# A change to a kernel

A Trainium2 kernel in raw Bass. Each change is traced through the code before it is run; then its result is given, and at the end why.

## The inputs

From the reference program:

~~~python
kernel_name = 'mk_gnn_preln_d4_gnn_r8_89e4c9'
~~~

The reference program's inputs, by name, type and shape:

~~~text
x: float32 [512, 512]
src: int32 [8704]
dst: int32 [8704]
edge_attr_64: float32 [8704, 64]
L0_gnn_Wq: float32 [512, 512]
L0_gnn_bq: float32 [512]
L0_gnn_Wk: float32 [512, 512]
L0_gnn_bk: float32 [512]
L0_gnn_Wv: float32 [512, 512]
L0_gnn_bv: float32 [512]
L0_gnn_Wo: float32 [512, 512]
L0_gnn_bo: float32 [512]
L0_gnn_W1: float32 [512, 1024]
L0_gnn_b1: float32 [1024]
L0_gnn_W2: float32 [1024, 512]
L0_gnn_b2: float32 [512]
L0_gnn_g1: float32 [512]
L0_gnn_be1: float32 [512]
L0_gnn_g2: float32 [512]
L0_gnn_be2: float32 [512]
L1_gnn_W1: float32 [1088, 512]
L1_gnn_b1: float32 [512]
L1_gnn_W2: float32 [512, 512]
L1_gnn_b2: float32 [512]
L1_gnn_W3: float32 [1024, 512]
L1_gnn_b3: float32 [512]
L1_gnn_W4: float32 [512, 512]
L1_gnn_b4: float32 [512]
L1_gnn_gamma: float32 [512]
L1_gnn_beta: float32 [512]
L2_gnn_W1: float32 [512, 16]
L2_gnn_b1: float32 [16]
L2_gnn_W2: float32 [16, 512]
L2_gnn_b2: float32 [512]
L3_gnn_Ws: float32 [3, 576, 512]
L3_gnn_bs: float32 [3, 512]
L3_gnn_gammas: float32 [3, 512]
L3_gnn_betas: float32 [3, 512]
~~~

## The kernel

This version passes the check below. Parts that the changes do not touch are left out, as marked.

~~~python
from contextlib import ExitStack
import concourse.bass as bass
from concourse import mybir
def gnn_stack_kernel(nc, ins, out):
    f32, f32r, bf16, i32 = mybir.dt.float32, mybir.dt.float32r, mybir.dt.bfloat16, mybir.dt.int32
    ALU, ACT, AX = mybir.AluOpType, mybir.ActivationFunctionType, mybir.AxisListType
    N, D = ins["x"].shape
    E, DE = ins["edge_attr_64"].shape
    P = 128
    NT = N // P
    T = E // P
    HEADS = 8
    HD = D // HEADS
    FT = ins["L0_gnn_W1"].shape[1] // P
    DH = ins["L2_gnn_W1"].shape[1]
    LAYERS = ins["L3_gnn_Ws"].shape[0]
    EPS = 1e-5
    SHIFT = 6
    WIN = 1 << SHIFT
    HALF = N // 2
    TOP = 1e8
    QUADS = T // 4
    assert N == D == 512 and T % 8 == 4 and 2 * DE == P and FT == 2 * NT
    ctx = ExitStack()
    with ctx:
        def sb(name, shape, dt=f32, to=ctx):
            return to.enter_context(nc.sbuf_tensor(name, shape, dt))
        src_table = nc.dram_tensor("src_table", (N, D), f32, kind="Internal").ap()
        dst_table = nc.dram_tensor("dst_table", (N, D), f32, kind="Internal").ap()
        eaT_dram = nc.dram_tensor("eaT_dram", (P, E), f32, kind="Internal").ap()
# ... lines 31 to 45 left out
        h = sb("h", [P, NT, D])
        hT = sb("hT", [P, NT, N])
        CT = sb("CT", [P, NT, N])
        EAT = sb("EAT", [DE + 1, N])
# ... lines 50 to 58 left out
        WA = sb("WA", [P, 8, NT * D])
# ... lines 60 to 71 left out
        a2 = sb("a2", [DH, N])
        wx_flat = WA[:, 5:8, :].rearrange("p l w -> p (l w)")
        e_raw = WA[:, 5:8, :].rearrange("p l w -> p (l w)")[:, 0:T * DE].rearrange("p (t d) -> p t d", d=DE)
        G = WA[:, 0:2, :].rearrange("p s (j d) -> p (s j) d", d=D)
        we_flat = WA[0:DE + 1, 3, :]
        def slot(k):
            return WA[:, k, :].rearrange("p (t d) -> p t d", d=D)
        with ExitStack() as a:
            y = sb("y", [P, NT, D], to=a)
            mask = sb("mask", [P, NT, N], to=a)
            qT = sb("qT", [P, NT, N], to=a)
            kT = sb("kT", [P, NT, N], to=a)
            v = sb("v", [P, NT, D], to=a)
            S = sb("S", [P, 2, HEADS, HALF], to=a)
            smx = sb("smx", [P, HALF], to=a)
            ssm = sb("ssm", [P, 2, HALF], to=a)
        S3 = (S[:, 0], S[:, 1], WA[:, 0, :].rearrange("p (h n) -> p h n", n=HALF))
        unmask = hT
        ea_sums = y[:, 0, :]
        w1c_raw = mask[:, 0, :]
        b2_raw = mask[0:33, 1, :]
        with ExitStack() as a:
            sb("sums_below", [P, NT * D], to=a)
            eaT_out = sb("eaT_out", [P, T * P], to=a)
            idx_i = sb("idx_i", [T, 2, P], i32, to=a)
            idx_f = sb("idx_f", [T, 2, P], to=a)
            e_split = sb("e_split", [P, 4, P], f32r, to=a)
            oh_src = sb("oh_src", [P, 2, N], f32r, to=a)
            oh_cnt = sb("oh_cnt", [P, 2, N], f32r, to=a)
        with ExitStack() as a:
            h_hi = sb("h_hi", [P, 2, NT, 2 * P], f32r, to=a)
            h_lo = sb("h_lo", [P, 2, NT, 2 * P], f32r, to=a)
            eaT = sb("eaT", [P, 2, 2 * P], f32r, to=a)
            eA = sb("eA", [P, 2, D], to=a)
            uA = sb("uA", [P, 2, D], to=a)
            mA = sb("mA", [P, 2, D], to=a)
            eB = sb("eB", [P, 2, D], to=a)
            uB = sb("uB", [P, 2, D], to=a)
            mB = sb("mB", [P, 4, D], to=a)
            oh = sb("oh", [P, 4, N], to=a)
        banks = ctx.enter_context(nc.psum_tensor("banks", [P, 8, 512], f32))
        bank = [banks[:, i, :] for i in range(8)]
        s = {name: ctx.enter_context(nc.semaphore(name)) for name in """
            consts ident_done idx_in idx_float idx_T idx_taken win_range win_value win_shift win_row
            x_in wq_in wk_in wv_in wo_in f1_in f2_in bcol_in
            rows_in
            w1a_in w1b_in w2_in w3_in w4_in wx_in affine_in we_in l2_in b2_in w1c_in
            rows1_in
            ea_in0 ea_in1 ea_in2 ea_in3 ea_hi ea_lo src_hot dst_hot counted ea_evac ea_out
            counts ct_taken cT_ready mask_ready unmask_ready deg_ready deg_taken dlog_done dinv_ready
            ln_stats ln_mv ln_log ln_rstd ln_nb h_ready hT_ready hT_taken
            qkv_ready qkv_taken w2hi_done w2lo_done w1chi_done w1clo_done b2_done
            s_ready s_masked s_max s_sub s_exp s_sum s_log s_rec att_ready av_done av_ready av_taken
            eat_ready eat_taken hb_done wo_ready y1_ready y_scaled hb2_done ff1_ready ff1_taken ff2_ready y2_ready
            x1_ready
            tab_ready ptab_taken qtab_taken src_stored dst_stored idx_now_set gath0 gath1 gath2 gath3 eaT0 eaT1
            preA expA topA sqA logA recA mishA hiA loA
            preB expB topB sqB logB recB mishB hotB scattered
            agg_ready agg_taken hb4_done u_ready u_x u_exp u_top u_sq u_log u_rec u_mish
            w4_ready y4_ready x2_ready
            t1_ready t1_taken a1_ready a1_sum a1_bias t2_done a2_ready a2_taken xb_done
            o2_ready x3_ready
            m_agg m_taken m_msg m_y m_shifted m_h result stored
            """.split()}
        block = ctx.enter_context(nc.Block())
        def need(eng, semaphore, value):
            if not isinstance(value, int) or value > 0:
                eng.wait_ge(semaphore, value)
        def rows(ap):
            return ap.rearrange("(t p) d -> p t d", p=P)
        def spread(name):
            return ins[name].rearrange("(a d) -> a d", a=1).to_broadcast([P, D])
        def ws(w):
            return bass.ds(w * WIN, WIN)
        EA_PARTS = ((0, 1), (1, 5), (5, 11), (11, QUADS))
        EAT_PARTS = ((0, 5), (5, 10), (10, 15), (15, QUADS))
# ... lines 148 to 150 left out
        ORDER = [(k, t) for k in (LN_IN0, LN_A) for t in range(NT)]
        for k, after in ((LN_B, LN_IN1), (LN_C, LN_IN2)):
# ... lines 153 to 155 left out
        def nth(k, t):
            return ORDER.index((k, t)) + 1
        @block.sync
        def _(eng):
            eng.dma_start(idx_i[:, 0, :], ins["dst"].rearrange("(t p) -> t p", p=P)).then_inc(s["idx_in"], 16)
            eng.dma_start(idx_i[:, 1, :], ins["src"].rearrange("(t p) -> t p", p=P)).then_inc(s["idx_in"], 16)
            attributes = ins["edge_attr_64"].rearrange("(t p) d -> p t d", p=P)
            for (a, b), loaded in zip(EA_PARTS, (s["ea_in0"], s["ea_in1"], s["ea_in2"], s["ea_in3"])):
                eng.dma_start(e_raw[:, 4 * a:4 * b, :], attributes[:, 4 * a:4 * b, :]).then_inc(loaded, 16)
                if a == 0:
                    eng.dma_start(xres[:, :, :], rows(ins["x"])).then_inc(s["x_in"], 16)
            eng.wait_ge(s["win_shift"], 1)
            eng.dma_start(win[0:1, :], win_i[:, :]).then_inc(s["win_row"], 16)
            for a, b in EAT_PARTS:
                eng.wait_ge(s["ea_evac"], 2 * b)
                eng.dma_start(eaT_dram[:, a * 4 * P:b * 4 * P], eaT_out[:, a * 4 * P:b * 4 * P]).then_inc(s["ea_out"], 16)
            w1 = ins["L1_gnn_W1"]
            eng.wait_ge(s["qkv_ready"], 2 * NT)
            eng.dma_start(slot(1), rows(w1[D:2 * D, :])).then_inc(s["w1b_in"], 16)
            eng.wait_ge(s["qkv_ready"], 3 * NT)
            eng.dma_start(slot(2), rows(ins["L1_gnn_W2"])).then_inc(s["w2_in"], 16)
            eng.wait_ge(s["av_ready"], NT)
            eng.dma_start(slot(0), rows(w1[0:D, :])).then_inc(s["w1a_in"], 16)
            eng.wait_ge(s["qkv_taken"], 3 * NT)
            eng.dma_start(brow[:, B1, :], spread("L1_gnn_b1")).then_inc(s["rows1_in"], 16)
            eng.wait_ge(s["hb_done"], NT)
            eng.dma_start(brow[:, B4, :], spread("L1_gnn_b4")).then_inc(s["rows1_in"], 16)
            eng.wait_ge(s["h_ready"], 2 * NT)
            eng.dma_start(brow[:, GAMMA, :], spread("L1_gnn_gamma")).then_inc(s["rows1_in"], 16)
            eng.dma_start(brow[:, BETA, :], spread("L1_gnn_beta")).then_inc(s["rows1_in"], 16)
            eng.wait_ge(s["ff1_ready"], FT)
            for c in range(2):
                eng.dma_start(slot(3 + c), rows(ins["L1_gnn_W3"][c * D:(c + 1) * D, :])).then_inc(s["w3_in"], 16)
            eng.wait_ge(s["hb2_done"], NT)
            eng.dma_start(brow[:, L2B2, :], spread("L2_gnn_b2")).then_inc(s["rows1_in"], 16)
            eng.wait_ge(s["w2lo_done"], NT)
            eng.dma_start(slot(2), rows(ins["L1_gnn_W4"])).then_inc(s["w4_in"], 16)
            eng.wait_ge(s["ff2_ready"], NT)
            for l in range(LAYERS):
                eng.dma_start(slot(5 + l), rows(ins["L3_gnn_Ws"][l, 0:D, :])).then_inc(s["wx_in"], 16)
            for t in range(NT):
                eng.wait_ge(s["ptab_taken"], t + 1)
# ... lines 198 to 201 left out
            def load_group(g, k, loaded):
                eng.dma_start(eaT[:, k, :].bitcast(f32), eaT_dram[:, bass.ds(g * (2 * P), 2 * P)]).then_inc(loaded, 16)
# ... lines 204 to 226 left out
        def _(eng):
            eng.memset(ident[:, :], 0.0).then_inc(s["consts"], 1)
            eng.iota(iota_n[:, :], pattern=[[1, N]], base=0, channel_multiplier=0,
                     allow_small_or_imprecise_dtypes=True).then_inc(s["consts"], 1)
            eng.memset(ones[:, :], 1.0).then_inc(s["consts"], 1)
            eng.memset(zrow[:, :], 0.0).then_inc(s["consts"], 1)
# ... lines 233 to 238 left out
            eng.wait_ge(s["counted"], 4)
            eng.dma_start(slot(0), rows(ins["L0_gnn_Wq"])).then_inc(s["wq_in"], 16)
            eng.dma_start(slot(1), rows(ins["L0_gnn_Wk"])).then_inc(s["wk_in"], 16)
            eng.dma_start(slot(2), rows(ins["L0_gnn_Wv"])).then_inc(s["wv_in"], 16)
            eng.wait_ge(s["counted"], 16)
            for name, lo, n in (("L0_gnn_bq", 0, 4), ("L0_gnn_bk", 4, 4), ("L0_gnn_b1", 8, 8), ("L1_gnn_b3", 16, 4)):
                eng.dma_start(bcol[:, lo:lo + n], ins[name].rearrange("(c p) -> p c", p=P),
                              allow_slow_non_contiguous=True).then_inc(s["bcol_in"], 16)
            eng.wait_ge(s["counted"], 24)
            for name, k in (("bv", BV), ("bo", BO), ("g1", G1), ("be1", BE1), ("b2", B2), ("g2", G2), ("be2", BE2)):
                eng.dma_start(brow[:, k, :], spread("L0_gnn_" + name)).then_inc(s["rows_in"], 16)
            eng.wait_ge(s["counted"], 40)
            eng.dma_start(slot(3), rows(ins["L0_gnn_Wo"])).then_inc(s["wo_in"], 16)
            for c in range(2):
                if c:
                    eng.wait_ge(s["counted"], T)
                eng.dma_start(slot(4 + c), rows(ins["L0_gnn_W1"][:, c * D:(c + 1) * D])).then_inc(s["f1_in"], 16)
            for c in range(2):
                eng.dma_start(slot(6 + c), rows(ins["L0_gnn_W2"][c * D:(c + 1) * D, :])).then_inc(s["f2_in"], 16)
            eng.dma_start(l2w1[:, :, :], rows(ins["L2_gnn_W1"])).then_inc(s["l2_in"], 16)
            eng.dma_start(l2w2[:, :], ins["L2_gnn_W2"]).then_inc(s["l2_in"], 16)
            eng.dma_start(l2b1[:, :], ins["L2_gnn_b1"].rearrange("(a d) -> a d", a=1).to_broadcast([P, DH])).then_inc(s["l2_in"], 16)
            eng.wait_ge(s["s_masked"], 2 * NT)
            for half in range(2):
                eng.dma_start(w1c_raw[half * DE:(half + 1) * DE, :], ins["L1_gnn_W1"][2 * D:2 * D + DE, :]).then_inc(s["w1c_in"], 16)
                eng.dma_start(b2_raw[32 * half:32 * half + 1, :], ins["L1_gnn_b2"].rearrange("(a d) -> a d", a=1)).then_inc(s["b2_in"], 16)
            gathered = (s["gath0"], s["gath1"], s["gath2"], s["gath3"])
            def gather_src(g, k):
                eng.tensor_copy(idx_now[:, k, 0:2], src_i[:, bass.ds(2 * g, 2)]).then_inc(s["idx_now_set"], 1)
                eng.tensor_copy(idx_now[:, k, 2:4], dst_i[:, bass.ds(2 * g, 2)]).then_inc(s["idx_now_set"], 1)
                eng.wait_ge(s["idx_now_set"], 2 * g + 2)
                eng.nop(nofuse=True)
                for j in range(2):
                    eng.indirect_dma_start(out=G[:, 2 * k + j, :], out_offset=None, in_=src_table,
                                           in_offset=bass.IndirectOffsetOnAxis(ap=idx_now[:, k, j:j + 1], axis=0)
                                           ).then_inc(gathered[k], 16)
            def gather_dst(k, before):
                eng.wait_ge(gathered[k], 64 * before + 32)
                eng.nop(nofuse=True)
                for j in range(2):
                    eng.indirect_dma_start(out=G[:, 2 * k + j, :], out_offset=None, in_=dst_table,
                                           in_offset=bass.IndirectOffsetOnAxis(ap=idx_now[:, k, 2 + j:3 + j], axis=0),
                                           compute_op=ALU.add).then_inc(gathered[k], 16)
# ... lines 282 to 300 left out
        def _(eng):
            eng.preload_act_table_set("natural_log_exp_and_others")
            eng.wait_ge(s["consts"], 7)
            def inverse_deviation(k, t, later=0):
                eng.wait_ge(s["ln_mv"], later + nth(k, t))
                eng.activation(lnv[:, k, t:t + 1], bn_mv[:, k, t, 1:2], ACT.Ln, bias=eps_c[:, 0:1]).then_inc(s["ln_log"], 1)
                eng.wait_ge(s["ln_log"], later + nth(k, t))
                eng.activation(rstd[:, k, t:t + 1], lnv[:, k, t:t + 1], ACT.Exp, scale=-0.5).then_inc(s["ln_rstd"], 1)
            def relu_norm(k, t, before, done):
                eng.wait_ge(s["ln_nb"], NT * before + t + 1)
                eng.activation(h[:, t, :], xres[:, t, :], ACT.Relu, bias=nbias[:, k, t:t + 1],
                               scale=rstd[:, k, t:t + 1]).then_inc(done, 1)
            def take_hT(before, t, pair):
                eng.wait_ge(s["hT_ready"], before + t + 1)
                eng.activation(hT[:, :, t * P:(t + 1) * P], pair[t % 2][:, :].rearrange("p (c n) -> p c n", n=P),
                               ACT.Copy).then_inc(s["hT_taken"], 1)
            def end_block(k, after, before):
                for t in range(NT + 3):
                    if t < NT:
                        inverse_deviation(k, t)
                    if 1 <= t < NT + 1:
                        inverse_deviation(after, t - 1)
                    if 2 <= t < NT + 2:
                        relu_norm(after, t - 2, before, s["h_ready"])
                    if t >= 3:
                        take_hT(NT * (before + 1), t - 3, bank[0:2])
            def high_parts(i, half):
                for q in (2 * half, 2 * half + 1):
                    need(eng, s["counted"], 4 * i + q - 3)
                    eng.activation(e_split[:, q, 0:DE], e_raw[:, bass.ds(4 * i + q, 1), :].rearrange("p a d -> p (a d)"),
                                   ACT.Copy).then_inc(s["ea_hi"], 1)
            def take_pair(i, half):
                eng.wait_ge(s["counted"], 4 * i + 2 * half + 2)
                eng.activation(eaT_out[:, bass.ds(i * (4 * P) + 2 * half * P, 2 * P)], bank[(5, 7)[half]][:, 0:2 * P], ACT.Copy
                               ).then_inc(s["ea_evac"], 1)
            eng.wait_ge(s["ea_in0"], 16)
# ... lines 337 to 344 left out
                    high_parts(i, 1)
                    take_pair(i, 0)
                for t in range(NT):
                    if a == 1:
                        inverse_deviation(LN_IN0, t)
                    if a == 5:
                        relu_norm(LN_IN0, t, 0, s["h_ready"])
            take_pair(QUADS - 1, 1)
            for t in range(NT):
                take_hT(0, t, bank[6:8])
            eng.wait_ge(s["counts"], 1)
            for t in range(NT):
                eng.activation(CT[:, t, :], bank[t][:, :], ACT.Copy).then_inc(s["ct_taken"], 1)
            eng.activation(ea_sums, bank[4][:, :], ACT.Copy).then_inc(s["ct_taken"], 1)
            eng.wait_ge(s["deg_taken"], 1)
            eng.activation(dlog[:, :], deg[:, :], ACT.Ln).then_inc(s["dlog_done"], 1)
            eng.wait_ge(s["dlog_done"], 1)
            eng.activation(dinv[:, :], dlog[:, :], ACT.Exp, scale=-0.5).then_inc(s["dinv_ready"], 1)
            for u in range(2 * NT):
                k = u % 2
                eng.wait_ge(s["s_sub"], u + 1)
                eng.activation(S3[u % 3], S3[u % 3], ACT.Exp).then_inc(s["s_exp"], 1)
                eng.wait_ge(s["s_sum"], u + 1)
                eng.activation(ssm[:, k, :], ssm[:, k, :], ACT.Ln).then_inc(s["s_log"], 1)
                eng.wait_ge(s["s_log"], u + 1)
                eng.activation(ssm[:, k, :], ssm[:, k, :], ACT.Exp, scale=-1.0).then_inc(s["s_rec"], 1)
                if u == NT:
                    eng.wait_ge(s["w2_in"], 16)
                    for t in range(NT):
                        eng.activation(w2_hi[:, t, :], slot(2)[:, t, :], ACT.Copy).then_inc(s["w2hi_done"], 1)
            for t in range(NT):
                eng.wait_ge(s["av_ready"], t + 1)
                eng.activation(hT[:, t, :], bank[4 + t][:, :], ACT.Copy).then_inc(s["av_taken"], 1)
            for t in range(NT + 1):
                if t < NT:
                    inverse_deviation(LN_A, t)
                if t == 1:
                    eng.wait_ge(s["eat_ready"], 1)
                    eng.activation(EAT[:, :], bank[6][0:DE + 1, :], ACT.Copy).then_inc(s["eat_taken"], 1)
                if t:
                    eng.wait_ge(s["wo_ready"], NT)
                    take_hT(NT, t - 1, bank[4:6])
            eng.wait_ge(s["w1c_in"], 32)
            eng.activation(w1c_hi[:, :], w1c_raw[:, :], ACT.Copy).then_inc(s["w1chi_done"], 1)
            eng.wait_ge(s["bcol_in"], 64)
            for f in range(FT):
                eng.wait_ge(s["ff1_ready"], f + 1)
                eng.activation((qT, kT)[f // NT][:, f % NT, :], bank[f % 4][:, :], ACT.Relu,
                               bias=bcol[:, 8 + f:9 + f]).then_inc(s["ff1_taken"], 1)
            end_block(LN_B, LN_IN1, 1)
            for t in range(NT):
                eng.wait_ge(s["tab_ready"], NT + t + 1)
                eng.activation(v[:, t, :], bank[t][:, :], ACT.Copy).then_inc(s["qtab_taken"], 1)
            def step(n, q, first=True, split=True, second=True, finish=True):
                p = q % 2
                if first:
                    eng.wait_ge(s["preA"], n + 1)
                    need(eng, s["sqA"], n - 1)
                    eng.activation(eA[:, p, :], bank[p][:, :], ACT.Exp).then_inc(s["expA"], 1)
                if finish:
# ... lines 405 to 408 left out
                if split:
                    m, k = (q - 1) % 2, (q - 1) % 4 // 2
                    eng.wait_ge(s["mishA"], n)
                    need(eng, s["preB"], n - 3 - m)
                    eng.activation(h_hi[:, k, 2 * m:2 * m + 2, :], mA[:, m, :].rearrange("p (c e) -> p c e", c=2),
                                   ACT.Copy).then_inc(s["hiA"], 1)
                if first:
                    eng.wait_ge(s["sqA"], n + 1)
# ... lines 417 to 419 left out
                if second:
                    eng.wait_ge(s["preB"], n - 2)
                    need(eng, s["sqB"], n - 4)
                    eng.activation(eB[:, 1 - p, :], bank[3 - p][:, :], ACT.Exp).then_inc(s["expB"], 1)
            for n in range(8):
# ... lines 425 to 431 left out
            for t in range(NT):
                eng.activation(mask[:, t, :], bank[4 + t][:, :], ACT.Copy).then_inc(s["agg_taken"], 1)
            for f in range(NT):
                eng.wait_ge(s["u_ready"], f + 1)
# ... lines 436 to 447 left out
            eng.wait_ge(s["a2_ready"], 1)
            eng.activation(a2[:, :], bank[3][0:DH, :], ACT.Copy).then_inc(s["a2_taken"], 1)
            for t in range(NT + 1):
                if t < NT:
# ... lines 452 to 454 left out
            with eng.Fori(0, LAYERS) as l:
                for f in range(NT):
                    eng.wait_ge(s["m_agg"], NT * l + f + 1)
                    eng.activation(hT[:, f, :], bank[f][:, :], ACT.Copy).then_inc(s["m_taken"], 1)
                for t in range(NT + 1):
                    if t < NT:
# ... lines 461 to 465 left out
        def _(eng):
            def transposes(src, t, to):
                for c in range(NT):
                    mm = eng.transpose(to[:, c * P:(c + 1) * P], src[:, t, c * P:(c + 1) * P], ident[:, :])
                return mm
            def product(to, lhs, rhs):
                for j, (a, b) in enumerate(zip(lhs, rhs)):
                    mm = eng.matmul(to, a, b, start=(j == 0), stop=(j == len(lhs) - 1))
                return mm
            def clear(to):
                eng.matmul(to, zrow[:, 0:to.shape[0]], zrow[:, :], start=True, stop=False, skip_group_check=True)
            def close(to):
                return eng.matmul(to, zrow[:, 0:to.shape[0]], zrow[:, :], start=False, stop=True, skip_group_check=True)
            eng.wait_ge(s["ident_done"], 1)
            eng.wait_ge(s["idx_float"], 1)
            eng.transpose(bank[6][:, 0:T], idx_f[:, 0, :], ident[0:T, 0:T])
            eng.transpose(bank[6][:, P:P + T], idx_f[:, 1, :], ident[0:T, 0:T]).then_inc(s["idx_T"], 1)
            def count(n, q, first=False):
                eng.wait_ge(s["src_hot"], n + 1)
                eng.wait_ge(s["dst_hot"], n + 1)
                for t in range(NT):
                    eng.matmul(bank[t][:, :], oh_src[:, q % 2, t * P:(t + 1) * P], oh_cnt[:, q % 2, :],
                               start=first, stop=False, skip_group_check=True)
                eng.wait_ge(s["ea_lo"], n + 1)
                eng.matmul(bank[4][:, :], e_split[:, q, :], oh_cnt[:, q % 2, :], start=first, stop=False, skip_group_check=True)
                eng.transpose(bank[(5, 7)[q // 2]][:, (q % 2) * P:(q % 2 + 1) * P], e_split[:, q, :].bitcast(f32), ident[:, :]).then_inc(s["counted"], 1)
# ... lines 492 to 498 left out
            for t in range(NT + 1):
                mm = close(bank[t][:, :])
            mm.then_inc(s["counts"], 1)
            def transpose_h(before, t, pair):
                eng.wait_ge(s["h_ready"], before + t + 1)
                if t >= 2:
                    eng.wait_ge(s["hT_taken"], before + t - 1)
                transposes(h, t, pair[t % 2]).then_inc(s["hT_ready"], 1)
# ... lines 507 to 511 left out
            for j, (k, loaded) in enumerate(((0, s["wq_in"]), (1, s["wk_in"]), (2, s["wv_in"]))):
                eng.wait_ge(loaded, 16)
                for t in range(NT):
                    n = NT * j + t
                    if n >= 2:
                        eng.wait_ge(s["qkv_taken"], n - 1)
                    weight = [slot(k)[:, c, t * P:(t + 1) * P] for c in range(NT)]
                    nodes = [hT[:, c, t * P:(t + 1) * P] for c in range(NT)]
                    if j < 2:
                        mm = product(bank[6 + n % 2][:, :], weight, [hT[:, c, :] for c in range(NT)])
                    else:
                        mm = product(bank[6 + n % 2][:, :], nodes, [slot(k)[:, c, :] for c in range(NT)])
                    mm.then_inc(s["qkv_ready"], 1)
            eng.wait_ge(s["ct_taken"], NT + 1)
            for t in range(NT):
                for c in range(NT):
                    mm = eng.matmul(bank[5][:, t:t + 1], CT[:, c, t * P:(t + 1) * P], ones[:, 0:1],
                                    start=(c == 0), stop=(c == NT - 1))
            mm.then_inc(s["deg_ready"], 1)
            for t in range(NT):
                for c in range(NT):
                    mm = eng.transpose(bank[t][:, c * P:(c + 1) * P], CT[:, c, t * P:(t + 1) * P], ident[:, :])
                mm.then_inc(s["cT_ready"], 1)
            def place(hd):
                return 4 * (hd // 4) + 2 * (hd % 2) + hd % 4 // 2
            def scores(u):
                half, m = u // NT, u % NT
                need(eng, s["s_sub"], u)
                for hd in range(HEADS):
                    at, lo = place(hd), HD * (hd % 2)
                    mm = eng.matmul(bank[at // 2][:, at % 2 * HALF:(at % 2 + 1) * HALF],
                                    kT[lo:lo + HD, hd // 2, m * P:(m + 1) * P],
                                    qT[lo:lo + HD, hd // 2, half * HALF:(half + 1) * HALF], start=True, stop=True)
                mm.then_inc(s["s_ready"], 1)
            def uniform(m, cs):
                eng.wait_ge(s["unmask_ready"], m + 1)
                for c in cs:
                    eng.matmul(bank[4 + c][:, :], v[:, m, c * P:(c + 1) * P], unmask[:, m, :],
                               start=(m == 0), stop=False, skip_group_check=True)
            def attend(u):
                half, m, k = u // NT, u % NT, u % 2
                eng.wait_ge(s["att_ready"], u + 1)
                for hd in range(HEADS):
                    lo = HD * (hd % 2)
                    mm = eng.matmul(bank[4 + hd // 2][lo:lo + HD, half * HALF:(half + 1) * HALF],
                                    v[:, m, hd * HD:(hd + 1) * HD], S3[u % 3][:, place(hd), :],
                                    start=False, stop=False, skip_group_check=True)
                mm.then_inc(s["av_done"], 1)
            eng.wait_ge(s["mask_ready"], NT)
            eng.wait_ge(s["qkv_taken"], 3 * NT)
            eng.wait_ge(s["deg_taken"], 1)
            for u in range(2 * NT + 2):
                if u < 2 * NT:
                    scores(u)
                if u < 2:
                    uniform(u, range(NT))
                elif u < 6:
                    uniform(2 + (u - 2) // 2, (0, 1) if u % 2 == 0 else (2, 3))
                if u >= 2:
                    attend(u - 2)
            for c in range(NT):
                close(bank[4 + c]).then_inc(s["av_ready"], 1)
            eng.wait_ge(s["av_taken"], NT)
            eng.wait_ge(s["wo_in"], 16)
            for t in range(NT):
                product(bank[t][:, :], [hT[:, c, t * P:(t + 1) * P] for c in range(NT)],
                        [slot(3)[:, c, :] for c in range(NT)]).then_inc(s["wo_ready"], 1)
            eng.matmul(bank[6][0:DE, :], ident[:, 0:DE], ea_sums, start=True, stop=False)
            eng.matmul(bank[6][0:DE, :], ident[:, DE:P], ea_sums, start=False, stop=True)
            for c in range(NT):
                mm = eng.matmul(bank[6][DE:DE + 1, :], ones[:, 0:1], CT[:, c, :], start=(c == 0), stop=(c == NT - 1))
            mm.then_inc(s["eat_ready"], 1)
            for t in range(NT):
                transpose_h(NT, t, bank[4:6])
            eng.wait_ge(s["hT_taken"], 2 * NT)
            eng.wait_ge(s["y1_ready"], NT)
            eng.wait_ge(s["f1_in"], 32)
            for f in range(FT):
                if f >= 4:
                    eng.wait_ge(s["ff1_taken"], f - 3)
                product(bank[f % 4][:, :], [slot(4 + f // NT)[:, c, (f % NT) * P:(f % NT + 1) * P] for c in range(NT)],
                        [hT[:, c, :] for c in range(NT)]).then_inc(s["ff1_ready"], 1)
            eng.wait_ge(s["ff1_taken"], FT)
            eng.wait_ge(s["eat_taken"], 1)
            eng.wait_ge(s["f2_in"], 32)
            for t in range(NT):
                product(bank[4 + t][:, :], [(qT, kT)[c // NT][:, c % NT, t * P:(t + 1) * P] for c in range(FT)],
                        [slot(6 + c // NT)[:, c % NT, :] for c in range(FT)]).then_inc(s["ff2_ready"], 1)
            eng.wait_ge(s["w1a_in"], 16)
            for t in range(NT + 1):
                if t < NT:
                    transpose_h(2 * NT, t, bank[0:2])
                if t:
                    i = t - 1
                    eng.wait_ge(s["hT_taken"], 2 * NT + i + 1)
                    if i == 0:
                        eng.wait_ge(s["y2_ready"], NT)
                    product(bank[4 + i][:, :], [hT[:, c, i * P:(i + 1) * P] for c in range(NT)],
                            [slot(0)[:, c, :] for c in range(NT)]).then_inc(s["tab_ready"], 1)
            eng.wait_ge(s["w1b_in"], 16)
            for t in range(NT):
                product(bank[t][:, :], [hT[:, c, t * P:(t + 1) * P] for c in range(NT)],
                        [slot(1)[:, c, :] for c in range(NT)]).then_inc(s["tab_ready"], 1)
            def first_layer(n, q, quad, g, g_use):
                p, k = q % 2, q // 2
                if p == 0:
                    eng.wait_ge((s["gath0"], s["gath1"], s["gath2"], s["gath3"])[g], 64 * g_use + 64)
                    eng.wait_ge((s["eaT0"], s["eaT1"])[k], 16 * quad + 16)
                need(eng, s["mishA"], n - 1)
                for c in range(2):
                    f = slice((2 * p + c) * P, (2 * p + c + 1) * P)
                    for j in range(2):
                        eng.matmul(bank[p][:, (2 * c + j) * P:(2 * c + j + 1) * P], G[:, 2 * g + j, f], ident[:, :],
                                   is_transpose=True, start=(c == 0 and j == 0), stop=False, skip_group_check=True)
                for c in range(2):
                    f = slice((2 * p + c) * P, (2 * p + c + 1) * P)
                    to = bank[p][:, 2 * c * P:2 * (c + 1) * P]
                    eng.matmul(to, w1c_hi[:, f], eaT[:, k, :], start=False, stop=False, skip_group_check=True)
                    mm = eng.matmul(to, w1c_lo[:, f], eaT[0:DE, k, :], start=False, stop=True, skip_group_check=True)
                mm.then_inc(s["preA"], 1)
            def second_layer(n, q, scattering=True):
                p, k = q % 2, q // 2
                if p == 0:
                    eng.wait_ge(s["hiA"], n + 2)
                    eng.wait_ge(s["loA"], n + 2)
                need(eng, s["mishB"], n - 1)
                to = bank[2 + p][:, :]
                mm = eng.matmul(to, ones_r[:, :], b2_rows[:, :], start=True, stop=False)
                if scattering:
                    mm.then_inc(s["scattered"], 1)
                for c in range(NT):
                    hi, lo = h_hi[:, k, c, p * P:(p + 1) * P], h_lo[:, k, c, p * P:(p + 1) * P]
                    eng.matmul(to, hi, w2_hi[:, c, :], start=False, stop=False)
                    eng.matmul(to, hi, w2_lo[:, c, :], start=False, stop=False)
                    mm = eng.matmul(to, lo, w2_hi[:, c, :], start=False, stop=(c == NT - 1))
                mm.then_inc(s["preB"], 1)
            def scatter(n, q):
                eng.wait_ge(s["mishB"], n + 1)
                eng.wait_ge(s["hotB"], n + 1)
                first = eng.value_load(win[0:1, bass.ds(2 * n, 1)], min_val=0, max_val=N // WIN - 1)
                end = eng.value_load(win[0:1, bass.ds(2 * n + 1, 1)], min_val=1, max_val=N // WIN)
                with eng.Fori(first, end) as w:
                    for t in range(NT):
                        eng.matmul(bank[4 + t][:, ws(w)], mB[:, q, t * P:(t + 1) * P], oh[:, q, ws(w)],
                                   start=False, stop=False, skip_group_check=True)
# ... lines 657 to 664 left out
            for t in range(NT):
                clear(bank[4 + t][:, :])
            def step(n, q, quad, g, g_use, first=True, scatters=True, second=True):
                if first:
                    first_layer(n, q, quad, g, g_use)
                if scatters:
                    scatter(n - 6, (q - 6) % 4)
                if second:
                    second_layer(n - 3, (q - 3) % 4, scattering=scatters)
# ... lines 674 to 696 left out
            for t in range(NT):
                product(bank[4 + t][:, :], [qT[:, c, t * P:(t + 1) * P] for c in range(NT)],
                        [slot(2)[:, c, :] for c in range(NT)]).then_inc(s["w4_ready"], 1)
            eng.wait_ge(s["l2_in"], 48)
            for t in range(NT + 1):
# ... lines 702 to 725 left out
            for t in range(NT):
                if t == 2:
                    eng.wait_ge(s["a1_sum"], NT)
                eng.matmul(bank[4 + t][:, :], a2[:, t * P:(t + 1) * P], l2w2[:, :], start=True, stop=True).then_inc(s["o2_ready"], 1)
            eng.wait_ge(s["wx_in"], 16 * LAYERS)
            eng.wait_ge(s["we_in"], 32 * LAYERS)
# ... lines 732 to 747 left out
        def _(eng):
# ... lines 749 to 759 left out
            def statistics(k, src, t, later=0):
                eng.bn_stats(bn_st[:, k, t, :], src[:, t, :]).then_inc(s["ln_stats"], 1)
                eng.wait_ge(s["ln_stats"], later + nth(k, t))
                eng.nop(nofuse=True)
                eng.bn_aggr(bn_mv[:, k, t, :], bn_st[:, k, t, :]).then_inc(s["ln_mv"], 1)
            def shift(k, t):
                eng.wait_ge(s["ln_rstd"], nth(k, t))
                eng.wait_ge(s["ln_mv"], nth(k, t))
                eng.scalar_tensor_tensor(nbias[:, k, t:t + 1], bn_mv[:, k, t, 0:1], -1.0, rstd[:, k, t:t + 1],
                                         ALU.mult, ALU.mult).then_inc(s["ln_nb"], 1)
# ... lines 770 to 774 left out
            def count(n, q):
                need(eng, s["counted"], n - 1)
                eng.tensor_scalar(oh_src[:, q % 2, :], iota_n[:, :], src_f[:, bass.ds(n, 1)], None, ALU.is_equal
                                  ).then_inc(s["src_hot"], 1)
                eng.tensor_scalar(oh_cnt[:, q % 2, :], iota_n[:, :], dst_f[:, bass.ds(n, 1)], None, ALU.is_equal
                                  ).then_inc(s["dst_hot"], 1)
                eng.wait_ge(s["ea_hi"], n + 1)
                eng.tensor_tensor(e_split[:, q, DE:2 * DE], e_raw[:, bass.ds(n, 1), :].rearrange("p a d -> p (a d)"), e_split[:, q, 0:DE].bitcast(f32),
                                  ALU.subtract).then_inc(s["ea_lo"], 1)
# ... lines 784 to 809 left out
            for t in range(NT):
                eng.wait_ge(s["cT_ready"], t + 1)
                eng.tensor_scalar(mask[:, t, :], bank[t][:, :], 1.0, None, ALU.min).then_inc(s["mask_ready"], 1)
                eng.wait_ge(s["mask_ready"], t + 1)
                eng.tensor_scalar(unmask[:, t, :], mask[:, t, :], 1.0, -1.0 / HEADS, ALU.subtract, ALU.mult).then_inc(s["unmask_ready"], 1)
            def weights(u):
                half, m, k = u // NT, u % NT, u % 2
                eng.wait_ge(s["s_rec"], u + 1)
                eng.tensor_tensor(ssm[:, k, :], ssm[:, k, :], mask[:, m, half * HALF:(half + 1) * HALF], ALU.mult
                                  ).then_inc(s["s_masked"], 1)
                eng.wait_ge(s["s_masked"], u + 1)
                eng.tensor_tensor(S3[u % 3], S3[u % 3], ssm[:, k, :].unsqueeze(1).to_broadcast([P, HEADS, HALF]),
                                  ALU.mult).then_inc(s["att_ready"], 1)
            raw = banks[:, 0:4, :].rearrange("p b (i n) -> p (b i) n", n=HALF)
            eng.wait_ge(s["mask_ready"], NT)
            for u in range(2 * NT):
                k = u % 2
                eng.wait_ge(s["s_ready"], u + 1)
                need(eng, s["s_sub"], u)
                eng.tensor_reduce(smx[:, :], raw.rearrange("p h n -> p n h"), AX.X, ALU.max).then_inc(s["s_max"], 1)
                eng.wait_ge(s["s_max"], u + 1)
                need(eng, s["av_done"], u - 2)
                eng.tensor_tensor(S3[u % 3], raw, smx[:, :].unsqueeze(1).to_broadcast([P, HEADS, HALF]),
                                  ALU.subtract).then_inc(s["s_sub"], 1)
                if u:
                    weights(u - 1)
                eng.wait_ge(s["s_exp"], u + 1)
                need(eng, s["att_ready"], u - 1)
                eng.tensor_reduce(ssm[:, k, :], S3[u % 3].rearrange("p h n -> p n h"), AX.X, ALU.add).then_inc(s["s_sum"], 1)
            weights(2 * NT - 1)
            def plus_row(k, done):
                for t in range(NT):
                    eng.tensor_tensor(h[:, t, :], h[:, t, :], brow[:, k, :], ALU.add).then_inc(done, 1)
            def plus_be2():
                for t in range(NT):
                    eng.tensor_tensor(xres[:, t, :], xres[:, t, :], brow[:, BE2, :], ALU.add).then_inc(s["xb_done"], 1)
# ... lines 846 to 855 left out
                        affine(k, t - 1, before, brow[:, gain, :], xres[:, t - 1, :], xres).then_inc(done, 1)
                        eng.wait_ge(done, t)
                        statistics(after, xres, t - 1)
                    if t >= 2:
                        shift(after, t - 2)
            eng.wait_ge(s["hT_ready"], NT)
            plus_row(BO, s["hb_done"])
            eng.wait_ge(s["hb_done"], NT)
            def affine(k, t, before, gain, plus, to, later=0):
                eng.wait_ge(s["ln_mv"], later + nth(k, t))
                eng.scalar_tensor_tensor(y[:, t, :], y[:, t, :], bn_mv[:, k, t, 0:1], gain,
                                         ALU.subtract, ALU.mult).then_inc(s["y_scaled"], 1)
                eng.wait_ge(s["y_scaled"], later + (NT * before + t + 1))
                eng.wait_ge(s["ln_rstd"], later + nth(k, t))
                return eng.scalar_tensor_tensor(to[:, t, :], y[:, t, :], rstd[:, k, t:t + 1], plus, ALU.mult, ALU.add)
            for t in range(NT + 1):
                if t < NT:
                    eng.wait_ge(s["wo_ready"], t + 1)
                    if t == 0:
                        eng.wait_ge(s["eat_ready"], 1)
                    eng.tensor_tensor(y[:, t, :], bank[t][:, :], h[:, t, :], ALU.add).then_inc(s["y1_ready"], 1)
                    eng.wait_ge(s["y1_ready"], t + 1)
                    statistics(LN_A, y, t)
                if t:
                    affine(LN_A, t - 1, 0, brow[:, G1, :], brow[:, BE1, :], h).then_inc(s["h_ready"], 1)
            plus_be2()
            eng.wait_ge(s["hT_ready"], 2 * NT)
            eng.wait_ge(s["h_ready"], 2 * NT)
            plus_row(B2, s["hb2_done"])
            eng.wait_ge(s["w1chi_done"], 1)
            eng.tensor_tensor(w1c_lo[:, :], w1c_raw[0:DE, :], w1c_hi[0:DE, :].bitcast(f32), ALU.subtract).then_inc(s["w1clo_done"], 1)
            for t in range(NT):
                eng.wait_ge(s["w2hi_done"], t + 1)
                eng.tensor_tensor(w2_lo[:, t, :], slot(2)[:, t, :], w2_hi[:, t, :].bitcast(f32), ALU.subtract).then_inc(s["w2lo_done"], 1)
            eng.wait_ge(s["b2_in"], 32)
            eng.tensor_copy(b2_rows[0:1, :], b2_raw[0:1, :]).then_inc(s["b2_done"], 1)
            eng.tensor_copy(b2_rows[32:33, :], b2_raw[32:33, :]).then_inc(s["b2_done"], 1)
# ... lines 893 to 903 left out
            plus_row(B4, s["hb4_done"])
            def step(n, q, first=True, split=True, second=True, finish=True):
                p = q % 2
                if first:
                    eng.wait_ge(s["expA"], n + 1)
                    eng.tensor_scalar(eA[:, p, :], eA[:, p, :], TOP, None, ALU.min).then_inc(s["topA"], 1)
                    eng.wait_ge(s["topA"], n + 1)
                    need(eng, s["mishA"], n - 1)
                    eng.scalar_tensor_tensor(uA[:, p, :], eA[:, p, :], 2.0, eA[:, p, :], ALU.add, ALU.mult).then_inc(s["sqA"], 1)
                if finish:
                    eng.wait_ge(s["recB"], n - 3)
                    need(eng, s["scattered"], n - 7)
                    eng.scalar_tensor_tensor(mB[:, q, :], uB[:, p, :], 1.0, bank[2 + p][:, :], ALU.subtract, ALU.mult,
                                             reverse0=True).then_inc(s["mishB"], 1)
                    eng.tensor_scalar(oh[:, q, :], iota_n[:, :], dst_f[:, bass.ds(n - 4, 1)], None, ALU.is_equal
                                      ).then_inc(s["hotB"], 1)
                if split:
                    m, k = (q - 1) % 2, (q - 1) % 4 // 2
                    eng.wait_ge(s["hiA"], n)
                    eng.wait_ge(s["mishA"], n)
                    need(eng, s["preB"], n - 3 - m)
                    eng.tensor_tensor(h_lo[:, k, 2 * m:2 * m + 2, :], mA[:, m, :].rearrange("p (c e) -> p c e", c=2),
                                      h_hi[:, k, 2 * m:2 * m + 2, :].bitcast(f32), ALU.subtract).then_inc(s["loA"], 1)
                if first:
# ... lines 928 to 930 left out
                    eng.scalar_tensor_tensor(mA[:, p, :], uA[:, p, :], 1.0, bank[p][:, :], ALU.subtract, ALU.mult,
                                             reverse0=True).then_inc(s["mishA"], 1)
                if second:
                    eng.wait_ge(s["expB"], n - 2)
# ... lines 935 to 945 left out
            def finish_u(f):
                eng.wait_ge(s["u_rec"], f + 1)
                eng.wait_ge(s["u_x"], f + 1)
                eng.scalar_tensor_tensor(qT[:, f, :], v[:, f, :], 1.0, kT[:, f, :], ALU.subtract, ALU.mult,
                                         reverse0=True).then_inc(s["u_mish"], 1)
            for f in range(NT):
                eng.wait_ge(s["u_ready"], f + 1)
# ... lines 953 to 1004 left out
_INS = """x src dst edge_attr_64 L0_gnn_Wq L0_gnn_bq L0_gnn_Wk L0_gnn_bk L0_gnn_Wv L0_gnn_bv L0_gnn_Wo L0_gnn_bo
# ... lines 1006 to 1008 left out
def kernel(**inputs):
# ... lines 1010 to 1014 left out
    for name in _INS:
        a = np.ascontiguousarray(inputs[name])
        arrays[f"in_{name}"] = a
        ins[name] = nc.dram_tensor(f"in_{name}", a.shape, mybir.dt.from_np(a.dtype), kind="ExternalInput").ap()
    out = nc.dram_tensor("out_x", inputs["x"].shape, mybir.dt.float32, kind="ExternalOutput").ap()
# ... lines 1020 to 1022 left out
~~~

## The check

Each version is built for the chip and then run in the instruction-level simulator with its race detector on. The run must end, and the outputs must be finite and agree with the reference within bounds. A version can fail by a data race, a semaphore race, a deadlock, NaN or inf, wrong values, a read of memory that it has not written, or a refusal by the build. The simulator fills memory that was never written with NaN and refuses most reads of bytes that still belong to an earlier tile.

## Change 1, to the kernel above

~~~diff
--- before.py
+++ after.py
@@ -87,7 +87,7 @@
             ssm = sb("ssm", [P, 2, HALF], to=a)
         S3 = (S[:, 0], S[:, 1], WA[:, 0, :].rearrange("p (h n) -> p h n", n=HALF))
         unmask = hT
-        ea_sums = y[:, 0, :]
+        ea_sums = y[:, NT - 1, :]
         w1c_raw = mask[:, 0, :]
         b2_raw = mask[0:33, 1, :]
         with ExitStack() as a:
@@ -121,7 +121,7 @@
             counts ct_taken cT_ready mask_ready unmask_ready deg_ready deg_taken dlog_done dinv_ready
             ln_stats ln_mv ln_log ln_rstd ln_nb h_ready hT_ready hT_taken
             qkv_ready qkv_taken w2hi_done w2lo_done w1chi_done w1clo_done b2_done
-            s_ready s_masked s_max s_sub s_exp s_sum s_log s_rec att_ready av_done av_ready av_taken
+            s_ready s_masked s_max s_sub s_exp s_sum s_log s_rec att_ready av_done av_taken
             eat_ready eat_taken hb_done wo_ready y1_ready y_scaled hb2_done ff1_ready ff1_taken ff2_ready y2_ready
             x1_ready
             tab_ready ptab_taken qtab_taken src_stored dst_stored idx_now_set gath0 gath1 gath2 gath3 eaT0 eaT1
@@ -174,7 +174,7 @@
             eng.dma_start(slot(1), rows(w1[D:2 * D, :])).then_inc(s["w1b_in"], 16)
             eng.wait_ge(s["qkv_ready"], 3 * NT)
             eng.dma_start(slot(2), rows(ins["L1_gnn_W2"])).then_inc(s["w2_in"], 16)
-            eng.wait_ge(s["av_ready"], NT)
+            eng.wait_ge(s["av_done"], 2 * NT)
             eng.dma_start(slot(0), rows(w1[0:D, :])).then_inc(s["w1a_in"], 16)
             eng.wait_ge(s["qkv_taken"], 3 * NT)
             eng.dma_start(brow[:, B1, :], spread("L1_gnn_b1")).then_inc(s["rows1_in"], 16)
@@ -360,8 +360,15 @@
             eng.activation(dlog[:, :], deg[:, :], ACT.Ln).then_inc(s["dlog_done"], 1)
             eng.wait_ge(s["dlog_done"], 1)
             eng.activation(dinv[:, :], dlog[:, :], ACT.Exp, scale=-0.5).then_inc(s["dinv_ready"], 1)
+            def take_half(half):
+                eng.wait_ge(s["av_done"], NT * (half + 1))
+                for t in range(NT):
+                    at = slice(half * HALF, (half + 1) * HALF)
+                    eng.activation(hT[:, t, at], bank[4 + t][:, at], ACT.Copy).then_inc(s["av_taken"], 1)
             for u in range(2 * NT):
                 k = u % 2
+                if u == NT + 2:
+                    take_half(0)
                 eng.wait_ge(s["s_sub"], u + 1)
                 eng.activation(S3[u % 3], S3[u % 3], ACT.Exp).then_inc(s["s_exp"], 1)
                 eng.wait_ge(s["s_sum"], u + 1)
@@ -372,9 +379,7 @@
                     eng.wait_ge(s["w2_in"], 16)
                     for t in range(NT):
                         eng.activation(w2_hi[:, t, :], slot(2)[:, t, :], ACT.Copy).then_inc(s["w2hi_done"], 1)
-            for t in range(NT):
-                eng.wait_ge(s["av_ready"], t + 1)
-                eng.activation(hT[:, t, :], bank[4 + t][:, :], ACT.Copy).then_inc(s["av_taken"], 1)
+            take_half(1)
             for t in range(NT + 1):
                 if t < NT:
                     inverse_deviation(LN_A, t)
@@ -543,39 +548,44 @@
                                     kT[lo:lo + HD, hd // 2, m * P:(m + 1) * P],
                                     qT[lo:lo + HD, hd // 2, half * HALF:(half + 1) * HALF], start=True, stop=True)
                 mm.then_inc(s["s_ready"], 1)
-            def uniform(m, cs):
-                eng.wait_ge(s["unmask_ready"], m + 1)
-                for c in cs:
-                    eng.matmul(bank[4 + c][:, :], v[:, m, c * P:(c + 1) * P], unmask[:, m, :],
-                               start=(m == 0), stop=False, skip_group_check=True)
+            def uniform(u):
+                half, m = u // NT, u % NT
+                if m == 0:
+                    need(eng, s["av_taken"], NT * half)
+                for c in range(NT):
+                    eng.matmul(bank[4 + c][:, half * HALF:(half + 1) * HALF], v[:, m, c * P:(c + 1) * P],
+                               unmask[:, m, half * HALF:(half + 1) * HALF], start=(m == 0), stop=False, skip_group_check=True)
             def attend(u):
-                half, m, k = u // NT, u % NT, u % 2
+                half, m = u // NT, u % NT
                 eng.wait_ge(s["att_ready"], u + 1)
                 for hd in range(HEADS):
                     lo = HD * (hd % 2)
                     mm = eng.matmul(bank[4 + hd // 2][lo:lo + HD, half * HALF:(half + 1) * HALF],
                                     v[:, m, hd * HD:(hd + 1) * HD], S3[u % 3][:, place(hd), :],
-                                    start=False, stop=False, skip_group_check=True)
+                                    start=False, stop=(m == NT - 1), skip_group_check=True)
                 mm.then_inc(s["av_done"], 1)
+            def project(t):
+                product(bank[t][:, :], [hT[:, c, t * P:(t + 1) * P] for c in range(NT)],
+                        [slot(3)[:, c, :] for c in range(NT)]).then_inc(s["wo_ready"], 1)
             eng.wait_ge(s["mask_ready"], NT)
+            eng.wait_ge(s["unmask_ready"], NT)
             eng.wait_ge(s["qkv_taken"], 3 * NT)
             eng.wait_ge(s["deg_taken"], 1)
             for u in range(2 * NT + 2):
                 if u < 2 * NT:
                     scores(u)
-                if u < 2:
-                    uniform(u, range(NT))
-                elif u < 6:
-                    uniform(2 + (u - 2) // 2, (0, 1) if u % 2 == 0 else (2, 3))
+                if u == 2 * NT + 1:
+                    eng.wait_ge(s["wo_in"], 16)
+                    eng.wait_ge(s["av_taken"], NT)
+                    eng.wait_ge(s["s_sub"], 2 * NT)
+                    project(0)
+                    project(1)
                 if u >= 2:
+                    uniform(u - 2)
                     attend(u - 2)
-            for c in range(NT):
-                close(bank[4 + c]).then_inc(s["av_ready"], 1)
-            eng.wait_ge(s["av_taken"], NT)
-            eng.wait_ge(s["wo_in"], 16)
-            for t in range(NT):
-                product(bank[t][:, :], [hT[:, c, t * P:(t + 1) * P] for c in range(NT)],
-                        [slot(3)[:, c, :] for c in range(NT)]).then_inc(s["wo_ready"], 1)
+            eng.wait_ge(s["av_taken"], 2 * NT)
+            project(2)
+            project(3)
             eng.matmul(bank[6][0:DE, :], ident[:, 0:DE], ea_sums, start=True, stop=False)
             eng.matmul(bank[6][0:DE, :], ident[:, DE:P], ea_sums, start=False, stop=True)
             for c in range(NT):
@@ -598,11 +608,9 @@
                 product(bank[4 + t][:, :], [(qT, kT)[c // NT][:, c % NT, t * P:(t + 1) * P] for c in range(FT)],
                         [slot(6 + c // NT)[:, c % NT, :] for c in range(FT)]).then_inc(s["ff2_ready"], 1)
             eng.wait_ge(s["w1a_in"], 16)
-            for t in range(NT + 1):
-                if t < NT:
-                    transpose_h(2 * NT, t, bank[0:2])
-                if t:
-                    i = t - 1
+            for t in range(NT):
+                transpose_h(2 * NT, t, bank[0:2])
+                for i in {NT - 2: range(NT - 1), NT - 1: (NT - 1,)}.get(t, ()):
                     eng.wait_ge(s["hT_taken"], 2 * NT + i + 1)
                     if i == 0:
                         eng.wait_ge(s["y2_ready"], NT)
@@ -871,7 +879,7 @@
             for t in range(NT + 1):
                 if t < NT:
                     eng.wait_ge(s["wo_ready"], t + 1)
-                    if t == 0:
+                    if t == NT - 1:
                         eng.wait_ge(s["eat_ready"], 1)
                     eng.tensor_tensor(y[:, t, :], bank[t][:, :], h[:, t, :], ALU.add).then_inc(s["y1_ready"], 1)
                     eng.wait_ge(s["y1_ready"], t + 1)
~~~

### Trace

1. Hunks in order.
 - `ea_sums` moves from `y[:, 0, :]` to `y[:, NT - 1, :]`.
 - Semaphore `av_ready` is dropped. The sync queue's load of `slot(0)` now waits `av_done` 8.
 - ACT gains `take_half`, called at u = 6 and after the loop. It writes half of `hT` from banks 4-7 and increments `av_taken` 4 times per call.
 - PE: `uniform` runs per half and per u, `attend` carries `stop`, the `close` calls go, and `project` 0 and 1 run before the last `attend`, 2 and 3 after `av_taken` 8.
 - PE: the first table loop is regrouped, with products 0-2 after transpose 2 and product 3 after transpose 3.
 - DVE: the `eat_ready` wait moves from t = 0 to t = 3.

2. Is the new `ea_sums` place safe? `y` is [P, 4, 512] fp32, 8 KiB, and the second stack's placeholder `sums_below` is [P, NT * D], the same 8 KiB at the same start. Slot 3 is therefore still under the placeholder, clear of `eaT_out`. ACT writes it under `ct_taken`, and PE waits `ct_taken` NT + 1 = 5 before reading it for bank 6. The next printed writer is DVE's `eng.tensor_tensor(y[:, t, :], ...)` at t = 3, which waits `eat_ready`. That increment sits on the last matmul of the bank 6 group, and the Trainium skill's TensorE page states that matmuls complete in program order, so both `ea_sums` reads are done. Slots 0-2 need no such wait now.

3. Does `slot(0)` get overwritten early? It is S3[2], used at u = 2 and u = 5. `av_done` 8 comes from the last matmul of `attend(7)`, after `attend(5)` on the same queue. The exp and the weighting precede each attend through `att_ready`. The load is ordered.

4. `unmask = hT`: does `take_half(0)` destroy mask data still to be read? It waits `av_done` 4, on `attend(3)`. PE order is uniform(0), attend(0), ..., uniform(3), attend(3), so columns 0:256 of `unmask` are finished. Uniform(4)-(7) read columns 256:512, which `take_half(0)` does not write. `take_half(1)` waits `av_done` 8, after uniform(7). DVE's writes of `unmask` precede everything, by the new `eng.wait_ge(s["unmask_ready"], NT)`.

5. Do accumulation bits survive? Half 0, m = 0: `start=True` into columns 0:256 of banks 4-7 over 128 partitions (lhsT is 128 wide). It clears the bank's bits and sets those columns. `attend(0)` writes partitions 0-63 or 64-127 of the same columns and adds. Uniform(1)-(3) and attends add. At half 1, uniform(4) with `start=True` clears the entire bank's bits, half 0's included. The Trainium skill's PSUM page says only bits go, not data, and that a second group opened this way spoils the first if it still accumulates. Here half 0 receives no further matmul, and uniform(4) waits `av_taken` 4, so its data has even been copied out. Uniform(5)-(7) and attend(4)-(7) add on set bits. The sum is as before: each half of the nodes gets every m once. `stop` lands on all eight heads at m = 3, covering both partition halves of all four banks, so dropping `close` leaves no part without a `stop`.

6. Bank conflicts. ACT reads banks 4-7 in `take_half(0)`. PE after attend(3) issues scores(6) into banks 0-3, then stops at `av_taken` 4. In `take_half(1)`, PE stops at `av_taken` 8 before bank 6 (`eat`) and banks 4, 5 (`transpose_h`). `project(0)` and `project(1)` write banks 0 and 1, last read by DVE's subtraction: `s_sub` 8 is waited. DVE then reads bank 0 under `wo_ready` 1 while PE may write bank 1 or banks 4-7: different banks. Project(2) and (3) use banks 2, 3, equally free by `s_sub` 8. The first use of banks 4-7 by uniform(0) follows `ct_taken`, `deg_taken` and `qkv_taken`.

7. Does project read the right part? `project(0)` and `(1)` read node columns 0:128 and 128:256, all in half 0, for channel chunks c = 0..3. `av_taken` 4 means all four chunks are copied. Meanwhile ACT cannot write `hT` half 1 until `av_done` 8, and those are other columns. Project(2) and (3) wait for 8. ACT's later `take_hT(NT, ...)` overwrites `hT` after `wo_ready` NT, all four projects.

8. Does the loop deadlock? First trips: PE u = 0, 1 issue scores only (scores(1) after `s_sub` 1), and u = 2 issues scores(2) after `s_sub` 2, uniform(0), attend(0) after `att_ready` 1. DVE u = 1 gives weights(0), needing `s_rec` 1 from ACT u = 0, with no wait on PE beyond scores(1). DVE at u = 3 needs `av_done` 1, available at PE u = 2.
 Middle: ACT at u = 6 waits `av_done` 4, so PE u = 5: attend(3) needs `att_ready` 4, weights(3) at DVE u = 4, done before ACT's u = 5 finishes. PE u = 6: scores(6) needs `s_sub` 6, given by DVE u = 5, then `av_taken` 4 from ACT, then attend(4) needs `att_ready` 5, weights(4) at DVE u = 5. DVE u = 6 needs `av_done` 4, weights(5), then `s_exp` 7 from ACT after its copies. DVE u = 7 needs `s_ready` 8 and `av_done` 5: scores(7) opens PE u = 7 after attend(4) and `s_sub` 7. No cycle.
 Last: PE u = 9 waits `wo_in`, `av_taken` 4, `s_sub` 8, projects, then attend(7) on `att_ready` 8 from `weights(7)`, which precedes DVE's `wo_ready` wait. `wo_in` comes from a load gated only on `counted` 40.

9. After the loop, DVE's y adds for t = 0, 1 can run. Affine(0) waits `ln_rstd` from ACT, which runs inverse_deviation(LN_A, 0) after `take_half(1)`. ACT at t = 1 waits `eat_ready`, which needs only `av_taken` 8 and the projects. DVE's t = 3 wait for it therefore closes too. `h` written by affine is not read by the projects.

10. Table loop, NT = 4. t = 0, 1: transposes into banks 0, 1. t = 2: `h_ready` 11 and `hT_taken` 9, transpose 2 into bank 0, then products i = 0, 1, 2 waiting `hT_taken` 9, 10, 11, with `y2_ready` at i = 0 before bank 4 is written. t = 3: `hT_taken` 10, transpose 3, product 3 after 12. Could product 0's delay past `h_ready` 11 starve anyone? ACT's `end_block` waits no `tab_ready`: iteration 4 gives relu_norm 2 and take 1, iteration 5 take 2, iteration 6 take 3. The printed part of DVE's loop there ends with `shift`, also without `tab_ready`. DVE's lines around the table takes are left out, so their place is not established in print. Bank 0's next products follow `hT_taken` 12.

11. Leftover names: no printed line uses `av_ready`; a use in a left-out line cannot be ruled out. `av_taken`'s other printed waits were all rewritten. ACT's added copies have legal PSUM-to-SBUF fp32 operands.

12. No fault was found. The riskiest new access is `take_half(0)` writing over `unmask` while half 1 is outstanding, closed by `eng.wait_ge(s["av_done"], NT * (half + 1))` and the split of columns. Next is the second `start=True` in the bank, closed by `need(eng, s["av_taken"], NT * half)`. The forecast is that the version passes, with doubt left only for left-out lines.

Verdict before the run: it passes the check (chance of passing: 88 in 100).

### Result

The version passed the check.

## Why change 1 passed

A near version failed with a data race:

~~~text
PsumBankConflict: PSUM bank conflict (core 0): Activation READ(banks) and the earlier PE WRITE(banks) both use PSUM bank 4, partitions 0-31, and nothing orders them: the earlier instruction is PE instruction #624 and engine Activation is only synchronized with PE instructions through #615.
Prior Instruction I-1701 :  PE Matmult wait:S[unmask_ready]>=4 out=[dt.float32@banks_set+2304:[[4096, 128], [1, 256]]] in=[dt.float32@hT_set+1280:[[2048, 128], [1, 256]], dt.float32@v_set+1024:[[2048, 128], [1, 128]]] start_tensor_calc=False stop_tensor_calc=False tile_size=(128, 128) tile_position=(0, 0) 
[cut]
~~~

From that version to this one:

~~~diff
--- before.py
+++ after.py
@@ -551,4 +551,6 @@
             def uniform(u):
                 half, m = u // NT, u % NT
+                if m == 0:
+                    need(eng, s["av_taken"], NT * half)
                 for c in range(NT):
                     eng.matmul(bank[4 + c][:, half * HALF:(half + 1) * HALF], v[:, m, c * P:(c + 1) * P],
@@ -567,4 +569,5 @@
                         [slot(3)[:, c, :] for c in range(NT)]).then_inc(s["wo_ready"], 1)
             eng.wait_ge(s["mask_ready"], NT)
+            eng.wait_ge(s["unmask_ready"], NT)
             eng.wait_ge(s["qkv_taken"], 3 * NT)
             eng.wait_ge(s["deg_taken"], 1)
@@ -572,6 +575,4 @@
                 if u < 2 * NT:
                     scores(u)
-                    eng.wait_ge(s["unmask_ready"], NT)
-                    uniform(u)
                 if u == 2 * NT + 1:
                     eng.wait_ge(s["wo_in"], 16)
@@ -581,4 +582,5 @@
                     project(1)
                 if u >= 2:
+                    uniform(u - 2)
                     attend(u - 2)
             eng.wait_ge(s["av_taken"], 2 * NT)
~~~

The place most easily broken is PSUM banks 4-7 at the turn from half 0 to half 1: ACT copies half 0 out of banks into which PE starts half 1.

The near version ran `uniform(u)` right after `scores(u)`. Its message names PE #624, a write at `banks_set+2304` (4·512+256: bank 4, half 1) reading `hT_set+1280` (2·512+256), so m = 2, half 1: the first matmul of `uniform(6)`. ACT was ordered only through #615, most likely the last matmul of `attend(3)`; the eight matmuls of `scores(6)` fill 616 to 623. The reader is likely `take_half(0)` on bank 4. It reads other columns, but the Trainium skill's PSUM page and the message both count conflicts by bank and partitions.

Now `uniform(u - 2)` places `uniform(4)` after `attend(3)`, and `need(eng, s["av_taken"], NT * half)` holds it until all four copies are done; later half 1 matmuls follow on PE. Both edits matter: at the old place that wait would need `attend(3)` from later on the same queue, a deadlock (not run).

The old order also let `uniform(4)`, with `start=True`, clear the bits before `attend(2)`, which by the PSUM page would then overwrite half 0's sum. The simulator's pass settles nothing about the chip.

The trace in hindsight. The forecast was right. Steps 5 and 6 decided it: `uniform(4)` waits for `av_taken` 4 before it writes banks 4-7, and half 0 gets no later matmul. Step 12 ranked this access second, behind the overwrite of `unmask`, but closed it with the line whose absence the near version shows. Step 10 left DVE's table takes open, and step 11 left open a hidden use of `av_ready`; the pass settles both for the simulator run. Step 8's statement on `wo_in` rests partly on left-out lines of the Pool queue.

To carry over. When an accumulation is split into column halves that share a PSUM bank, check that a second half opened with `start=True` has its first matmul after the first half's last one, and that the second half's matmuls are ordered against the copy out of that bank, because disjoint columns do not separate either the accesses or the bits that `start=True` clears.
